# A change to a kernel

A Trainium2 kernel in Tile. Each change is traced through the code before it is run; then its result is given, and at the end why.

## The reference

~~~python
import numpy as np
import jax
import jax.numpy as jnp
def _softmax(x, axis=-1):
    return jax.nn.softmax(x, axis=axis)
def _gelu(x):
    return jax.nn.gelu(x, approximate=True)
def _silu(x):
    return jax.nn.silu(x)
def _sigmoid(x):
    return jax.nn.sigmoid(x)
def _layernorm(x, axis=-1, eps=1e-05):
    m = jnp.mean(x, axis=axis, keepdims=True)
    v = jnp.var(x, axis=axis, keepdims=True)
    return (x - m) / jnp.sqrt(v + eps)
def _scatter_add(tgt, idx, src, axis=0):
    return tgt.at[idx].add(src)
def _segment_sum(src, seg, n):
    return jax.ops.segment_sum(src, seg, n)
kernel_name = 'mk_adaln_d1_jaxref_r4_bd6188'
def setup_inputs(seed: int=0):
    np.random.seed(seed)
    _w = jnp.asarray
    def _L0_attn_setup():
        import jax, jax.numpy as jnp
        import numpy as np
        D_MODEL = 256
        N_HEADS = 16
        SEQ_LEN = 512
        BATCH = 4
        D_HEAD = D_MODEL // N_HEADS
        key = jax.random.key(seed)
        ks = jax.random.split(key, 5)
        s = 1.0 / np.sqrt(D_MODEL)
        x = jax.random.normal(ks[0], (BATCH, SEQ_LEN, D_MODEL), dtype=jnp.float32)
        W_qkv = jax.random.uniform(ks[1], (3 * D_MODEL, D_MODEL), jnp.float32, -s, s)
        b_qkv = jax.random.uniform(ks[2], (3 * D_MODEL,), jnp.float32, -s, s)
        W_o = jax.random.uniform(ks[3], (D_MODEL, D_MODEL), jnp.float32, -s, s)
        b_o = jax.random.uniform(ks[4], (D_MODEL,), jnp.float32, -s, s)
        return {'x': x, 'W_qkv': W_qkv, 'b_qkv': b_qkv, 'W_o': W_o, 'b_o': b_o}
    _L0_attn_in = _L0_attn_setup()
    def _L0_ffn_setup():
        import jax, jax.numpy as jnp
        import numpy as np
        D_MODEL, D_FF, N_EXPERTS, TOP_K = (256, 512, 8, 2)
        B, S = (2, 512)
        key = jax.random.key(seed)
        k1, k2, k3, k4 = jax.random.split(key, 4)
        scale = 0.02
        return {'x': jax.random.normal(k1, (B, S, D_MODEL), dtype=jnp.float32), 'gate_w': jax.random.normal(k2, (D_MODEL, N_EXPERTS), dtype=jnp.float32) * scale, 'w1': jax.random.normal(k3, (N_EXPERTS, D_MODEL, D_FF), dtype=jnp.float32) * scale, 'w2': jax.random.normal(k4, (N_EXPERTS, D_FF, D_MODEL), dtype=jnp.float32) * scale}
    _L0_ffn_in = _L0_ffn_setup()
    _L0_c = _w((lambda *s: np.random.randn(*s).astype(np.float32) * 0.05)(4, 256))
    _L0_wmod = _w((lambda *s: np.random.randn(*s).astype(np.float32) * 0.05)(256, 6 * 256) * 256 ** (-0.5))
    _d = {'L0_attn_x': _L0_attn_in['x'], 'L0_attn_W_qkv': _L0_attn_in['W_qkv'], 'L0_attn_b_qkv': _L0_attn_in['b_qkv'], 'L0_attn_W_o': _L0_attn_in['W_o'], 'L0_attn_b_o': _L0_attn_in['b_o'], 'L0_ffn_gate_w': _L0_ffn_in['gate_w'], 'L0_ffn_w1': _L0_ffn_in['w1'], 'L0_ffn_w2': _L0_ffn_in['w2'], 'L0_c': _L0_c, 'L0_wmod': _L0_wmod}
    _x0 = _d['L0_attn_x']
    _d['L0_attn_x'] = jax.random.normal(jax.random.fold_in(jax.random.key(seed), 1), (4, 1024, 256), dtype=_x0.dtype)
    del _x0
    return _d
def reference(L0_attn_x, L0_attn_W_qkv, L0_attn_b_qkv, L0_attn_W_o, L0_attn_b_o, L0_ffn_gate_w, L0_ffn_w1, L0_ffn_w2, L0_c, L0_wmod):
    def _L0_attn_ref(x, W_qkv, b_qkv, W_o, b_o):
        import jax, jax.numpy as jnp
        import numpy as np
        D_MODEL = 256
        N_HEADS = 16
        SEQ_LEN = 512
        BATCH = 4
        D_HEAD = D_MODEL // N_HEADS
        b, t, d = x.shape
        qkv = x @ W_qkv.T + b_qkv
        qkv = qkv.reshape(b, t, 3, N_HEADS, D_HEAD)
        Q, K, V = jnp.moveaxis(qkv, 2, 0)
        Q = Q.transpose(0, 2, 1, 3)
        K = K.transpose(0, 2, 1, 3)
        V = V.transpose(0, 2, 1, 3)
        scores = jnp.einsum('bhqd,bhkd->bhqk', Q, K) / np.sqrt(D_HEAD)
        causal = jnp.triu(jnp.full((t, t), -jnp.inf, dtype=scores.dtype), k=1)
        attn = jax.nn.softmax(scores + causal, axis=-1)
        O = jnp.einsum('bhqk,bhkd->bhqd', attn, V)
        O = O.transpose(0, 2, 1, 3).reshape(b, t, d)
        return O @ W_o.T + b_o
    def _L0_ffn_ref(x, gate_w, w1, w2):
        import jax, jax.numpy as jnp
        import numpy as np
        D_MODEL, D_FF, N_EXPERTS, TOP_K = (256, 512, 8, 2)
        B, S = (2, 512)
        router_logits = jnp.einsum('bsd,de->bse', x, gate_w)
        top_logits, top_idx = jax.lax.top_k(router_logits, TOP_K)
        top_w = jax.nn.softmax(top_logits, axis=-1)
        combine = jnp.sum(jax.nn.one_hot(top_idx, N_EXPERTS, dtype=x.dtype) * top_w[..., None], axis=-2)
        h = jax.nn.silu(jnp.einsum('bsd,edf->ebsf', x, w1))
        y = jnp.einsum('ebsf,efd->ebsd', h, w2)
        out = jnp.einsum('ebsd,bse->bsd', y, combine)
        return out
    x = L0_attn_x
    mod = (_silu(L0_c) @ L0_wmod).reshape(L0_c.shape[0], 6, 1, -1)
    sa, ca, ga, sb, cb, gb = (mod[:, 0], mod[:, 1], mod[:, 2], mod[:, 3], mod[:, 4], mod[:, 5])
    ga = (2 * (ga >= 0) - 1) * jnp.maximum(jnp.abs(ga), 0.25)
    gb = (2 * (gb >= 0) - 1) * jnp.maximum(jnp.abs(gb), 0.25)
    h = _layernorm(x, axis=-1) * (1 + ca) + sa
    x = x + ga * _L0_attn_ref(h, L0_attn_W_qkv, L0_attn_b_qkv, L0_attn_W_o, L0_attn_b_o)
    h = _layernorm(x, axis=-1) * (1 + cb) + sb
    x = x + gb * _L0_ffn_ref(h, L0_ffn_gate_w, L0_ffn_w1, L0_ffn_w2)
    return x
_drawn_inputs = setup_inputs
def setup_inputs(seed=0):
    import zlib
    import numpy as np
    out = dict(_drawn_inputs(seed))
    spreads = {}
    factors = {'L0_attn_W_qkv': 7.467,
     'L0_attn_b_qkv': 8.0,
     'L0_attn_W_o': 5.903,
     'L0_attn_b_o': 21.513,
     'L0_ffn_gate_w': 4.912,
     'L0_ffn_w1': 4.274,
     'L0_ffn_w2': 4.233,
     'L0_c': 3.062,
     'L0_wmod': 3.011}
    for name, (base, spread) in spreads.items():
        noise = np.random.default_rng([zlib.crc32(name.encode()), seed]).standard_normal(out[name].shape)
        drawn = base * np.exp(spread * noise) if base else spread * noise
        out[name] = jnp.asarray(drawn.astype(out[name].dtype))
    for name, factor in factors.items():
        out[name] = (out[name] * factor).astype(out[name].dtype)
    return out
~~~

## The kernel

This version passes the check below. Parts that the changes do not touch are left out, as marked.

~~~python
from collections import deque
from contextlib import ExitStack
import concourse.bass as bass
import concourse.tile as tile
from concourse import mybir
from concourse.masks import make_identity
from concourse._compat import with_exitstack
F32 = mybir.dt.float32
I32 = mybir.dt.int32
BF16 = mybir.dt.bfloat16
AF = mybir.ActivationFunctionType
ALU = mybir.AluOpType
AX = mybir.AxisListType
PSUM = bass.MemoryType.PSUM
DRAM = bass.MemoryType.DRAM
P = 128
D = 256
NDC = D // P
H = 16
DH = D // H
HW = 32
NQD = H * HW // P
E = 8
FF = 512
NFC = FF // P
BLK = 256
RW = D + 3
# ... lines 28 to 51 stand in the diff
        t = 4 * half + i
        nc.vector.tensor_scalar(
            xn[:, i, :], x_b[:, t, :], mv[:, t, 0:1], rs[:, t : t + 1], ALU.subtract, ALU.mult
        )
    return xn
def transposed(nc, ps, xn, dc, ident, out, scale, bias):
    for i in range(4):
        nc.tensor.transpose(ps[:, i * P : (i + 1) * P], xn[:, i, dc * P : (dc + 1) * P], ident)
    nc.scalar.activation(out, ps, AF.Identity, bias=bias, scale=scale)
# ... lines 61 to 78 left out
):
    nc = tc.nc
    B, T, _ = x.shape
    NT = T // P
    NH = T // 512
    NTOK = B * T
    NB = (2 * NTOK - E) // BLK + E
    EARLY = -(-(2 * (NTOK - T) - E * (BLK - 1)) // BLK)
# ... lines 87 to 89 left out
    xpool = ctx.enter_context(tc.tile_pool(name="xpool", bufs=1))
# ... lines 91 to 96 left out
    xs = [xpool.tile([P, NT, D], F32, tag=f"x{b}", name=f"x{b}") for b in range(B)]
# ... lines 98 to 102 left out
    ident = ctile([P, P], "ident")
# ... lines 104 to 120 left out
    lower, upto = ctile([P, E, E], "lower"), ctile([P, E, E], "upto")
# ... lines 122 to 127 left out
    before, ones = ctile([P, P], "before"), ctile([P, P], "ones")
# ... lines 129 to 150 left out
    cumt = ctile([P, NT + 1, E], "cumt")
    nc.gpsimd.memset(cumt, 0.0)
    eps = ctile([P, 1], "eps")
# ... lines 154 to 157 left out
    gw = ctile([P, NDC, E], "gw")
    wq_s, wk_s = ctile([P, NDC, D], "wq_s"), ctile([P, NDC, D], "wk_s")
    with tc.tile_pool(name="setup", bufs=1) as sp, tc.tile_pool(name="setup2", bufs=2) as sp2, tc.tile_pool(
        name="setup_ps", bufs=2, space=PSUM
    ) as sps:
# ... lines 163 to 180 left out
        rest = sp.tile([B, 4, D], F32, name="rest")
        for n in range(2):
            ps_g = sps.tile([B, 512], F32, name="ps_g")
            for dc in range(NDC):
                nc.tensor.matmul(
                    ps_g, sc[:, dc, :], wm[:, dc, 512 * (n + 1) : 512 * (n + 2)],
                    start=(dc == 0), stop=(dc == NDC - 1),
                )
            nc.vector.tensor_copy(rest[:, 2 * n : 2 * n + 2, :], ps_g.rearrange("b (i d) -> b i d", d=D))
        rows = sp.tile([B, 4, D], F32, name="rows")
        g = rest[:, 0:4:3, :]
        sg = sp.tile([B, 2, D], F32, name="sg")
        nc.gpsimd.tensor_scalar(sg, g, 0.0, 2.0, ALU.is_ge, ALU.mult)
        nc.vector.scalar_tensor_tensor(g, g, -1.0, g, ALU.mult, ALU.max)
        nc.vector.tensor_scalar(g, g, 0.25, None, ALU.max)
        nc.vector.scalar_tensor_tensor(rows[:, 0:2, :], sg, -1.0, g, ALU.add, ALU.mult)
        nc.gpsimd.tensor_scalar(rows[:, 2, :], rest[:, 2, :], 1.0, None, ALU.add)
        nc.gpsimd.tensor_copy(rows[:, 3, :], rest[:, 1, :])
        nc.scalar.dma_start(out=mods, in_=rows)
    with tc.tile_pool(name="fill", bufs=1) as fp:
# ... lines 201 to 205 left out
        for rows in (blank, slots[JUNK : JUNK + BLK, :]):
            nc.scalar.dma_start(out=rows.rearrange("(p j) d -> p j d", p=P), in_=fill)
    rp = ctx.enter_context(tc.tile_pool(name="rp", bufs=1))
    route = {}
    def tmp(name, shape, dtype=F32):
        return rp.tile(shape, dtype, tag=name, name=name)
    def apart(inst, group, others, reason):
        for o in others:
            tc.declare_no_dep(inst, group=o, reason=reason)
        tc.add_to_no_dep_group(group, inst)
    def in_order(inst):
        tc.keep_in_program_order(inst)
    def route_pieces(b, misc):
        def begin():
            route["md"] = tmp("md", [P, 2, D])
            for k in range(2):
# ... lines 222 to 303 stand in the diff
            at = tmp("at", [P, NT, E])
            nc.vector.tensor_tensor(
                at, ps.rearrange("p (t e) -> p t e", e=E), ebase.unsqueeze(1).to_broadcast([P, NT, E]), ALU.add
            )
            slot = tmp("slot", [P, 2, NT])
            for k in range(2):
                nc.vector.tensor_tensor(sels[k], sels[k], at, ALU.mult)
                nc.vector.tensor_reduce(slot[:, k, :], sels[k], AX.X, ALU.add)
            route["slot"], route["sloti"] = slot, tmp("sloti", [P, 2, NT], I32)
        def send(k, t):
            hr, at = route["hr"], route["sloti"][:, k, t : t + 1]
            if t == 0:
                if k == 0:
                    in_order(nc.gpsimd.tensor_copy(hr[:, :, D].bitcast(I32), token[:, b, :]))
                    in_order(nc.gpsimd.tensor_copy(hr[:, :, D + 2], batch[:, b, :]))
                in_order(nc.gpsimd.tensor_copy(hr[:, :, D + 1], top_w[:, b, k, :]))
            in_order(nc.scalar.copy(at, route["slot"][:, k, t : t + 1]))
            sent = nc.gpsimd.indirect_dma_start(
                out=slots, out_offset=bass.IndirectOffsetOnAxis(ap=at, axis=0), in_=hr[:, t, :], in_offset=None,
            ).ins
            reason = "no two tokens have the same slot, and none has a slot of an earlier full block or a blank"
            if b < B - 1:
# ... lines 326 to 337 stand in the diff
        count = tmp("count", [P, E])
        nc.vector.tensor_copy(count, ps)
        return count
    def n_blocks(count, least, name):
        n = NTOK // BLK
        first = tmp("first_n", [P, n])
        nc.vector.tensor_scalar(first, steps, float(least), None, ALU.add)
        more = tmp("more", [P, E, n])
        nc.vector.tensor_tensor(
            more, count.unsqueeze(2).to_broadcast([P, E, n]), first.unsqueeze(1).to_broadcast([P, E, n]), ALU.is_ge
        )
        nb = tmp(name, [P, E])
        nc.vector.tensor_reduce(nb, more, AX.X, ALU.add)
        return nb
    def ends_of(nb):
        ends = tmp("ends", [P, E, E])
        nc.vector.tensor_tensor(ends, nb.unsqueeze(1).to_broadcast([P, E, E]), upto, ALU.mult)
        end = tmp("end", [P, E])
        nc.vector.tensor_reduce(end, ends, AX.X, ALU.add)
        return end
    def fill_table(table, nb, end, skip):
        n = table.shape[2]
        past = tmp("past", [P, n, E])
        nc.vector.tensor_tensor(
            past, blocks[:, 0:n].unsqueeze(2).to_broadcast([P, n, E]),
            end.unsqueeze(1).to_broadcast([P, n, E]), ALU.is_ge,
        )
        expert, first, live = tmp("expert", [P, n]), tmp("first", [P, n]), tmp("live", [P, n])
        nc.vector.tensor_reduce(expert, past, AX.X, ALU.add)
        width = tmp("width", [P, E])
        nc.vector.tensor_tensor(width, skip[:, 0:E], skip[:, 1 : E + 1], ALU.subtract)
        nc.vector.tensor_tensor(width, width, nb, ALU.add)
        nc.vector.tensor_tensor(past, past, width.unsqueeze(1).to_broadcast([P, n, E]), ALU.mult)
        nc.vector.tensor_reduce(first, past, AX.X, ALU.add)
        nc.vector.scalar_tensor_tensor(first, blocks[:, 0:n], skip[:, 0:1], first, ALU.add, ALU.subtract)
        nc.vector.tensor_scalar(first, first, float(BLK), None, ALU.mult)
        nc.vector.tensor_scalar(live, expert, float(E), None, ALU.is_lt)
# ... lines 375 to 379 left out
    def early_pieces(misc):
        def ends():
            route["full"] = n_blocks(counts(misc), BLK, "full")
            route["end"] = ends_of(route["full"])
        def table():
            nc.vector.memset(taken, 0.0)
            fill_table(tables[0], route["full"], route["end"], taken)
        def rest():
            ahead = tmp("ahead", [P, E])
            nc.vector.tensor_tensor(ahead, route["end"], route["full"], ALU.subtract)
            nc.vector.tensor_scalar(ahead, ahead, -1.0, float(EARLY), ALU.mult, ALU.add)
            nc.vector.tensor_scalar(ahead, ahead, 0.0, None, ALU.max)
            nc.vector.tensor_tensor(taken[:, 0:E], ahead, route["full"], ALU.min)
            nc.vector.tensor_copy(taken[:, E : E + 1], taken[:, E - 1 : E])
        return [ends, table, rest]
    def late_table(misc):
        route["count"] = count = counts(misc)
        at = tmp("blanks", [P, E])
        nc.vector.tensor_tensor(at, count, ebase, ALU.add)
        nc.vector.tensor_copy(blank_at, at)
        nb = n_blocks(count, 1, "part")
        nc.vector.tensor_tensor(nb, nb, taken[:, 0:E], ALU.subtract)
        fill_table(tables[1], nb, ends_of(nb), taken)
# ... lines 403 to 412 left out
    def number(i, k, top, engine):
        table, at = (tables[0], i) if i < EARLY else (tables[1], i - EARLY)
# ... lines 415 to 442 left out
    def turned(xb, ps, xt):
        for dc in range(NDC):
            for j in range(NJ):
                nc.tensor.transpose(ps[:, dc, j * P : (j + 1) * P], xb[:, j, dc * P : (dc + 1) * P], ident)
        nc.vector.tensor_copy(xt, ps)
        return xt
# ... lines 449 to 475 left out
    FIRST = 2
    with ExitStack() as actx:
        def pool(name, bufs, **kw):
            return actx.enter_context(tc.tile_pool(name=name, bufs=bufs, **kw))
# ... lines 480 to 483 left out
        wgp = pool("wgp", 1)
        small = pool("small", 3)
# ... lines 486 to 499 left out
        for src, dst in ((bq, bq_s), (bk, bk_s)):
            for a in range(2):
                for j in range(4):
                    r = 64 * a + DH * j
                    nc.scalar.dma_start(out=dst[r : r + DH, :], in_=src[HW * j : HW * j + DH, a : NQD : 2])
        nc.vector.tensor_scalar(bq_s, bq_s, SCALE, None, ALU.mult)
        wv_s = load(wv.rearrange("(c p) n -> p c n", p=P), [P, NDC, D], "wv_s")
        bv_s = load(bv.partition_broadcast(P), [P, D], "bv_s", nc.scalar)
        for b in range(1, B):
            nc.sync.dma_start(out=xs[b], in_=x_view[b])
# ... lines 510 to 513 left out
        bo_s = load(wo[DH : DH + 1, :].to_broadcast([P, D]), [P, D], "bo_s")
        nc.sync.dma_start(out=gw, in_=gate_w.rearrange("(c p) e -> p c e", p=P))
        NU = B * NQD
        vaug = [None] * 2
        vaug[B % 2] = atile([P, NT, H, HW], f"vaug{B % 2}")
# ... lines 519 to 521 left out
        vaug[(B - 1) % 2] = atile([P, NT, H, HW], f"vaug{(B - 1) % 2}")
# ... lines 523 to 526 left out
        for i in range(3):
            nc.gpsimd.memset(qTs[i], 0.0)
            nc.scalar.copy(kTs[i], extra.to_broadcast([P, T]))
        unused = atile([P, 512], "unused")
        zrows = dnp.tile([4, T], F32, tag="zrows", name="zrows")
        nc.sync.dma_start(out=zrows, in_=qTs[0][0:4, :])
        st = {}
        def bank(name):
            return ps_sc.tile([P, 512], F32, tag="sc", name=name)
        def misc():
# ... lines 537 to 543 stand in the diff
                    if dc == 0:
                        st["xn", b] = normalized(nc, xnp, xs[b], *st["ln", b], half, "a")
                    transposed(
                        nc, misc(), st["xn", b], dc, ident,
                        st["hT", b][:, dc, half * 512 : (half + 1) * 512],
                        scale1[:, dc, b : b + 1], modT[:, dc, b : b + 1],
                    )
                return run
            out = [piece(h, dc) for h in range(NH) for dc in range(NDC)]
            return [lambda f=out[0]: (begin(), f())] + out[1:]
        def v_pieces(b):
            def piece(t):
                def run():
                    ps = misc()
                    for dc in range(NDC):
                        nc.tensor.matmul(
                            ps[:, 0:D], st["hT", b][:, dc, t * P : (t + 1) * P], wv_s[:, dc, :],
                            start=(dc == 0), stop=(dc == NDC - 1),
                        )
                    nc.vector.tensor_tensor(
                        vaug[b % 2][:, t, :, 0:DH],
                        ps[:, 0:D].rearrange("p (h d) -> p h d", d=DH),
                        bv_s.rearrange("p (h d) -> p h d", d=DH),
                        ALU.add,
                    )
                return run
            return [piece(t) for t in range(NT)]
        def qk_pieces(b, c):
            def piece(which, part):
                def run():
                    if part == 0:
                        st[which, b, c] = qkc.tile([P, T], F32, tag=which, name=which)
                    w = wq_s if which == "qc" else wk_s
                    cols = slice(part * 256, (part + 1) * 256)
                    ps = misc()[:, 0:256]
                    for dc in range(NDC):
                        nc.tensor.matmul(
                            ps, w[:, dc, c * P : (c + 1) * P], st["hT", b][:, dc, cols],
                            start=(dc == 0), stop=(dc == NDC - 1),
                        )
                    bias, scale = (bq_s, SCALE) if which == "qc" else (bk_s, 1.0)
                    nc.scalar.activation(
                        st[which, b, c][:, cols], ps, AF.Identity, bias=bias[:, c : c + 1], scale=scale
                    )
                return run
            return [piece(w, part) for part in range(T // 256) for w in ("qc", "kc")]
        def spread(u):
            def run():
                b, qd = divmod(u, NQD)
                nc.sync.dma_start(out=qTs[u % 3][DH : P : HW, :], in_=zrows)
                for src, dst in ((st["qc", b, qd // 2], qTs[u % 3]), (st["kc", b, qd // 2], kTs[u % 3])):
                    for j in range(4):
                        r = 64 * (qd % 2) + DH * j
                        nc.sync.dma_start(out=dst[HW * j : HW * j + DH, :], in_=src[r : r + DH, :])
# ... lines 598 to 601 left out
        def m_step(u, i, j):
            qt, kb = m_steps[i]
            half = qt // 4
# ... lines 605 to 612 left out
            if not last:
                if ("mf", u) not in st:
                    st["mf", u] = mxp.tile([P, 4, 4], F32, tag="mf", name="mf")
                nc.vector.tensor_reduce(st["mf", u][:, j, qt - 4 : qt - 3], ps, AX.X, ALU.max)
                return
            if ("mx", u, half) not in st:
                st["mx", u, half] = mxp.tile([P, 4, 4], F32, tag="mx", name="mx")
# ... lines 620 to 624 left out
        def max_rows(u, half):
            def run():
                ps = misc()[0:16, 0:P]
                nc.tensor.transpose(ps, st["mx", u, half].rearrange("p j i -> p (j i)"), ident)
                rows = mxp.tile([16, P], F32, tag="rows", name="rows")
                nc.scalar.copy(rows, ps)
                nc.sync.dma_start(
                    out=qTs[u % 3][DH : P : HW, half * 512 : (half + 1) * 512], in_=rows
                )
# ... lines 634 to 646 left out
        def weigh(i, scores):
            qb, kt = s_steps[i]
            n = 512 - max(0, kt - 4 * qb) * P
            if kt >= 4 * qb:
                for ps in scores:
                    nc.tensor.matmul(ps[:, 0:P], qmask, unit, start=False, stop=True)
            return [exponential(ps, n) for ps in scores]
# ... lines 654 to 657 left out
        def av_step(u, i, pts):
            b, qd = divmod(u, NQD)
            qb, kt = s_steps[i]
            r0 = max(0, kt - 4 * qb) * P
            if kt == 0:
                st["av"] = ps_av.tile([P, 512], F32, tag="av", name="av")
            av = st["av"]
            for j in range(4):
                nc.tensor.matmul(
                    av[HW * j : HW * (j + 1), r0:512], vaug[b % 2][:, kt, 4 * qd + j, :],
# ... lines 668 to 673 left out
            nc.scalar.copy(ot, av)
            if ("oc", b, qd // 2) not in st:
                st["oc", b, qd // 2] = ocp.tile([P, T], F32, tag="oc", name="oc")
            oc = st["oc", b, qd // 2]
            at = 64 * (qd % 2)
            sums = nrm.tile([P, 16], F32, tag="sums", name="sums")
            nc.sync.dma_start(out=sums, in_=ot[DH : P : HW, :])
# ... lines 681 to 683 left out
            def invert():
                in_order(nc.vector.reciprocal(sums, sums))
                inv = dnp.tile([4, 512], F32, tag="inv", name="inv")
                nc.sync.dma_start(out=inv.rearrange("j (c i) -> (j c) i", i=16), in_=sums)
                rec = nrm.tile([P, 512], F32, tag="rec", name="rec")
                nc.sync.dma_start(
                    out=rec[at : at + 64, :], in_=inv.unsqueeze(1).to_broadcast([4, DH, 512])
                )
                st["rec", u, qb] = rec
            def divide():
                rec = st.pop(("rec", u, qb))
                nc.gpsimd.tensor_tensor(
# ... lines 696 to 713 stand in the diff
                    ps = misc()
                    for c in range(2):
                        nc.tensor.matmul(
                            ps[:, 0:D], st["oc", b, c][:, t * P : (t + 1) * P], st["wg", b][:, c, :],
                            start=(c == 0), stop=(c == 1),
                        )
                    nc.vector.tensor_tensor(xs[b][:, t, :], xs[b][:, t, :], ps[:, 0:D], ALU.add)
                    if t % 4 == 3:
                        at = slice(t - 3, t + 1)
                        begun = nc.sync.dma_start(out=out_view[b, :, at, :], in_=xs[b][:, at, :]).ins
                        if b < B - 1:
                            apart(begun, "begun", ("begun",), "each token is written once")
                        else:
                            others = "begun", "begun last", *(f"block{i}" for i in range(FIRST))
                            apart(begun, "begun last", others, "the first blocks have no tokens of the last batch")
                return run
            return [piece(t) for t in range(NT)]
        for f in (
            ln_pieces(0) + qk_pieces(0, 0) + [spread(0)] + qk_pieces(0, 1)
# ... lines 733 to 739 left out
        first = [{} for _ in range(FIRST)]
        def first_pieces():
            def load(i):
                w = xs[1 + i].rearrange("p t d -> p (t d)")
                kc = qkc.tile([P, T], F32, tag="kc", name="kc")
                xb = kc[:, 0 : NJ * RW].rearrange("p (j d) -> p j d", d=RW)
                fetch_rows(i, xb)
                half = NDC * FF
                wa, wb = load_weights(
                    i, w[:, 0:half].rearrange("p (c f) -> p c f", f=FF),
                    w[:, half : 2 * half].rearrange("p (c d) -> p c d", d=D),
                )
                first[i].update(xb=xb, wa=wa, wb=wb)
            def prepare(i):
                if i == 0:
                    h = st["first hs"] = htp.tile([P, NDC, T], F32, tag="hT", name="hT")
                    for k in range(FIRST):
                        first[k]["hs"] = h[:, k, :].rearrange("p (c n) -> p c n", n=BLK)
                    for name in ("xt", "y"):
                        qc = qkc.tile([P, T], F32, tag="qc", name="qc")
                        for k in range(FIRST):
                            first[k][name] = qc[:, 512 * k : 512 * (k + 1)].rearrange("p (a n) -> p a n", n=BLK)
                f = first[i]
                share = mxp.tile([P, 4, 4], F32, tag="mf", name="mf")[:, 0:NJ, 0:B]
                gs = xs[0][:, B + NJ * i : B + NJ * (i + 1), :]
# ... lines 765 to 775 stand in the diff
        def first_answer(i):
            f = first[i]
            ps = misc().rearrange("p (j d) -> p j d", d=D)
# ... lines 779 to 785 stand in the diff
            for k, f in enumerate(av_step(*av)):
                soon.append((step + 3 + 2 * k, f))
        for u in range(NU):
            b, qd = divmod(u, NQD)
            if u + 2 < NU:
                spread(u + 2)()
            if qd == 0 and b + 1 < B:
                st["rest"] = ln_pieces(b + 1) + qk_pieces(b + 1, 0), v_pieces(b + 1) + qk_pieces(b + 1, 1)
            if b + 1 < B:
                one, two = st["rest"]
# ... lines 796 to 813 stand in the diff
                    if u + 1 < NU:
                        m_step(u + 1, i, (j + 2) % 4)
                    if j % 2:
                        pts.extend(weigh(i, scores[j - 1 :]))
                    if j == 1 and pending is not None:
                        finish(pending)
                if u + 1 < NU and m_steps[i] == (4, 0):
                    todo.appendleft(max_rows(u + 1, 0))
                pending = u, i, pts
                while soon and soon[0][0] <= step:
# ... lines 824 to 830 stand in the diff
                todo.popleft()()
            if u + 1 < NU:
                todo.appendleft(max_rows(u + 1, 1))
        finish(pending)
        late = wo_pieces(B - 1)
        for f in late[: NT // 2]:
            f()
        first_hidden(0)
        invert, divide = (f for _, f in soon)
# ... lines 840 to 843 left out
        for f in late[NT // 2 :]:
            f()
        first_answer(1)
    with ExitStack() as ectx:
        def pool(name, bufs, **kw):
            return ectx.enter_context(tc.tile_pool(name=name, bufs=bufs, **kw))
        AHEAD = 3
        LOADED = FIRST + E
# ... lines 852 to 861 left out
        w1_s = kept.tile([P, E, NDC, FF], F32, name="w1_s")
        w2_s = kept.tile([P, E, NFC, D], F32, name="w2_s")
        def misc():
            return ps_x.tile([P, 512], F32, tag="x", name="ps_r")
# ... lines 866 to 869 left out
                return xb, *load_weights(i, *weights())
            return xb, lambda: number(i, 0, E - 1, mybir.EngineType.Activation), None
        def weights():
            wa = wp.tile([P, NDC, FF], F32, tag="wa", name="wa")
            return wa, wp.tile([P, NFC, D], F32, tag="wb", name="wb")
        def copied(number):
            e = number()
            wa, wb = weights()
# ... lines 878 to 884 stand in the diff
                sends.popleft()()
        fetched = deque(fetch(i) for i in range(FIRST, FIRST + AHEAD))
        ready, last = None, None
        for i in range(FIRST, NB + 2):
            if i == EARLY - AHEAD:
                while sends:
                    sends.popleft()()
            if i < NB:
                xb, wa, wb = fetched.popleft()
                if i >= LOADED:
                    wa, wb = copied(wa)
                xt = turned(
                    xb, ps_x.tile([P, NDC, BLK], F32, tag="x", name="ps_x"),
                    xtp.tile([P, NDC, BLK], F32, tag="xt", name="xt"),
                )
                gs = gates_of(
                    xb, gp.tile([P, NJ, B], F32, tag="share", name="share"),
                    gp.tile([P, NJ, D], F32, tag="gs", name="gs"),
                )
                new = xt, xb, wa, wb, gs
            send_on()
            if i + AHEAD < NB:
                fetched.append(fetch(i + AHEAD))
            if i - FIRST < E:
                e = E - 1 - (i - FIRST)
# ... lines 910 to 927 left out
def kernel(**inputs):
# ... lines 929 to 958 left out
    for name, v in laid.items():
        v = np.ascontiguousarray(v)
        arrays[f"in_{name}_dram"] = v
        args.append(
            nc.dram_tensor(f"in_{name}_dram", v.shape, mybir.dt.from_np(v.dtype), kind="ExternalInput").ap()
        )
    args.append(nc.dram_tensor("out_0_dram", laid["x"].shape, F32, kind="ExternalOutput").ap())
# ... lines 966 to 969 left out
~~~

## The check

Each version is built for the chip and then run in the instruction-level simulator with its race detector on. The run must end, and the outputs must be finite and agree with the reference within bounds. A version can fail by a data race, a semaphore race, a deadlock, NaN or inf, wrong values, a read of memory that it has not written, or a refusal by the build. The simulator fills memory that was never written with NaN and refuses most reads of bytes that still belong to an earlier tile. Tile gives a tile its slot at its first write; tiles of one tag take their slots in the order in which the code first writes them, while other ready work may be reordered; a deadlock over slots is found when the kernel is built.

## Change 1, to the kernel above

~~~diff
--- before.py
+++ after.py
@@ -28,24 +28,25 @@
 EPS = 1e-5
 MASKED = -(2.0**127)
 SCALE = 1.0 / DH**0.5
-def layer_norm_stats(nc, pool, x_b, eps, tag):
+def layer_norm_pieces(nc, pool, x_b, eps, tag):
     nt = x_b.shape[1]
     mv = pool.tile([P, nt, 2], F32, tag=f"mv{tag}", name=f"mv{tag}")
-    for t in range(nt):
+    rs = pool.tile([P, nt], F32, tag=f"rs{tag}", name=f"rs{tag}")
+    def stats(t):
         st = pool.tile([P, 6], F32, tag=f"st{tag}", name=f"st{tag}")
         nc.vector.bn_stats(st, x_b[:, t, :])
         nc.vector.bn_aggr(mv[:, t, :], st)
-    ve = pool.tile([P, nt], F32, tag=f"ve{tag}", name=f"ve{tag}")
-    nc.vector.tensor_scalar(ve, mv[:, :, 1], EPS, None, ALU.add)
-    rs = pool.tile([P, nt], F32, tag=f"rs{tag}", name=f"rs{tag}")
-    nc.scalar.activation(rs, mv[:, :, 1], AF.Sqrt, bias=eps)
-    nc.vector.reciprocal(rs, rs)
-    nw = pool.tile([P, nt], F32, tag=f"nw{tag}", name=f"nw{tag}")
-    nc.vector.tensor_tensor(nw, rs, rs, ALU.mult)
-    nc.vector.tensor_tensor(nw, nw, ve, ALU.mult)
-    nc.vector.tensor_scalar(nw, nw, -0.5, 1.5, ALU.mult, ALU.add)
-    nc.vector.tensor_tensor(rs, rs, nw, ALU.mult)
-    return mv, rs
+    def inverse():
+        ve = pool.tile([P, nt], F32, tag=f"ve{tag}", name=f"ve{tag}")
+        nc.vector.tensor_scalar(ve, mv[:, :, 1], EPS, None, ALU.add)
+        nc.scalar.activation(rs, mv[:, :, 1], AF.Sqrt, bias=eps)
+        nc.vector.reciprocal(rs, rs)
+        nw = pool.tile([P, nt], F32, tag=f"nw{tag}", name=f"nw{tag}")
+        nc.vector.tensor_tensor(nw, rs, rs, ALU.mult)
+        nc.vector.tensor_tensor(nw, nw, ve, ALU.mult)
+        nc.vector.tensor_scalar(nw, nw, -0.5, 1.5, ALU.mult, ALU.add)
+        nc.vector.tensor_tensor(rs, rs, nw, ALU.mult)
+    return (mv, rs), [lambda t=t: stats(t) for t in range(nt)] + [inverse]
 def normalized(nc, pool, x_b, mv, rs, half, tag):
     xn = pool.tile([P, 4, D], F32, tag=f"xn{tag}", name=f"xn{tag}")
     for i in range(4):
@@ -222,82 +223,81 @@
                 nc.sync.dma_start(out=route["md"][:, k, :], in_=mods[b, 2 + k, :].partition_broadcast(P))
             route["hr"] = tmp("hr", [P, NT, RW])
             route["lg"] = tmp("lg", [P, NT, E])
-            route["ln"] = layer_norm_stats(nc, rp, xs[b], eps, "b")
-        def rows(half):
-            def run():
-                mv, rs = route["ln"]
-                for i in range(4):
-                    t = 4 * half + i
-                    row = route["hr"][:, t, 0:D]
-                    nc.vector.scalar_tensor_tensor(
-                        row, xs[b][:, t, :], mv[:, t, 0:1], route["md"][:, 0, :], ALU.subtract, ALU.mult
+            route["ln"], route["ln_pieces"] = layer_norm_pieces(nc, rp, xs[b], eps, "b")
+        def ln(*ks):
+            for k in ks:
+                route["ln_pieces"][k]()
+        def row(t):
+            mv, rs = route["ln"]
+            r = route["hr"][:, t, 0:D]
+            in_order(nc.vector.scalar_tensor_tensor(
+                r, xs[b][:, t, :], mv[:, t, 0:1], route["md"][:, 0, :], ALU.subtract, ALU.mult
+            ))
+            nc.vector.scalar_tensor_tensor(r, r, rs[:, t : t + 1], route["md"][:, 1, :], ALU.mult, ALU.add)
+        def turned(half, dc):
+            if dc == 0:
+                route["h2T"] = tmp("h2T", [P, NDC, 512])
+            ps = misc()
+            for i in range(4):
+                nc.tensor.transpose(
+                    ps[:, i * P : (i + 1) * P], route["hr"][:, 4 * half + i, dc * P : (dc + 1) * P], ident
+                )
+            nc.scalar.copy(route["h2T"][:, dc, :], ps)
+        def logits(half):
+            ps = misc()
+            for i in range(4):
+                for dc in range(NDC):
+                    nc.tensor.matmul(
+                        ps[:, i * E : (i + 1) * E], route["h2T"][:, dc, i * P : (i + 1) * P], gw[:, dc, :],
+                        start=(dc == 0), stop=(dc == NDC - 1),
                     )
-                    nc.vector.scalar_tensor_tensor(
-                        row, row, rs[:, t : t + 1], route["md"][:, 1, :], ALU.mult, ALU.add
-                    )
-            return run
-        def turned(half, dc):
-            def run():
-                if dc == 0:
-                    route["h2T"] = tmp("h2T", [P, NDC, 512])
-                ps = misc()
-                for i in range(4):
-                    nc.tensor.transpose(
-                        ps[:, i * P : (i + 1) * P], route["hr"][:, 4 * half + i, dc * P : (dc + 1) * P], ident
-                    )
-                nc.scalar.copy(route["h2T"][:, dc, :], ps)
-            return run
-        def logits(half):
-            def run():
-                ps = misc()
-                for i in range(4):
-                    for dc in range(NDC):
-                        nc.tensor.matmul(
-                            ps[:, i * E : (i + 1) * E], route["h2T"][:, dc, i * P : (i + 1) * P], gw[:, dc, :],
-                            start=(dc == 0), stop=(dc == NDC - 1),
-                        )
-                nc.vector.tensor_copy(
-                    route["lg"][:, 4 * half : 4 * half + 4, :],
-                    ps[:, 0 : 4 * E].rearrange("p (i e) -> p i e", e=E),
-                )
-            return run
-        def choose():
+            nc.vector.tensor_copy(
+                route["lg"][:, 4 * half : 4 * half + 4, :],
+                ps[:, 0 : 4 * E].rearrange("p (i e) -> p i e", e=E),
+            )
+        def compare():
             lg = route["lg"]
             other = lg.unsqueeze(2).to_broadcast([P, NT, E, E])
             own = lg.unsqueeze(3).to_broadcast([P, NT, E, E])
-            gt, eq = tmp("gt", [P, NT, E, E]), tmp("eq", [P, NT, E, E])
-            nc.vector.tensor_tensor(gt, other, own, ALU.is_gt)
-            nc.vector.tensor_tensor(eq, other, own, ALU.is_equal)
-            nc.vector.tensor_tensor(eq, eq, lower.unsqueeze(1).to_broadcast([P, NT, E, E]), ALU.mult)
+            route["gt"], route["eq"] = tmp("gt", [P, NT, E, E]), tmp("eq", [P, NT, E, E])
+            in_order(nc.vector.tensor_tensor(route["gt"], other, own, ALU.is_gt))
+            nc.vector.tensor_tensor(route["eq"], other, own, ALU.is_equal)
+        def count():
+            gt, eq = route["gt"], route["eq"]
+            in_order(nc.vector.tensor_tensor(eq, eq, lower.unsqueeze(1).to_broadcast([P, NT, E, E]), ALU.mult))
             nc.vector.tensor_tensor(gt, gt, eq, ALU.add)
-            rank = tmp("rank", [P, NT, E])
-            nc.vector.tensor_reduce(rank, gt, AX.X, ALU.add)
-            sels, tops = [], []
-            for k in range(2):
-                s = tmp(f"sel{k}", [P, NT, E])
-                nc.vector.tensor_scalar(s, rank, float(k), None, ALU.is_equal)
-                pr = tmp("pr", [P, NT, E])
-                nc.vector.tensor_tensor(pr, s, lg, ALU.mult)
-                top = tmp(f"top{k}", [P, NT])
-                nc.vector.tensor_reduce(top, pr, AX.X, ALU.add)
-                sels.append(s)
-                tops.append(top)
-            route["sels"] = sels
-            ex = tmp("ex", [P, NT])
+        def ranks():
+            route["rank"] = tmp("rank", [P, NT, E])
+            in_order(nc.vector.tensor_reduce(route["rank"], route["gt"], AX.X, ALU.add))
+            route["sels"], route["tops"] = [None] * 2, [None] * 2
+            select(0)
+        def select(k):
+            route["sels"][k] = s = tmp(f"sel{k}", [P, NT, E])
+            in_order(nc.vector.tensor_scalar(s, route["rank"], float(k), None, ALU.is_equal))
+            pr = tmp("pr", [P, NT, E])
+            nc.vector.tensor_tensor(pr, s, route["lg"], ALU.mult)
+            route["tops"][k] = top = tmp(f"top{k}", [P, NT])
+            nc.vector.tensor_reduce(top, pr, AX.X, ALU.add)
+        def second():
+            select(1)
+            tops = route["tops"]
+            route["ex"] = ex = tmp("ex", [P, NT])
             nc.vector.tensor_tensor(ex, tops[1], tops[0], ALU.subtract)
             nc.scalar.activation(ex, ex, AF.Exp)
-            wa = tmp("wa", [P, NT])
-            nc.vector.tensor_scalar(wa, ex, 1.0, None, ALU.add)
+        def shares():
+            ex, wa = route["ex"], tmp("wa", [P, NT])
+            in_order(nc.vector.tensor_scalar(wa, ex, 1.0, None, ALU.add))
             nc.vector.reciprocal(top_w[:, b, 0, :], wa)
             nc.vector.tensor_tensor(top_w[:, b, 1, :], top_w[:, b, 0, :], ex, ALU.mult)
+            route["both"] = tmp("both", [P, NT, E])
+            nc.vector.tensor_tensor(route["both"], route["sels"][0], route["sels"][1], ALU.add)
+        def sums():
+            if b > 0:
+                in_order(nc.vector.tensor_copy(cumt[:, 0, :], cumt[:, NT, :]))
+            for t in range(NT):
+                nc.vector.tensor_tensor(cumt[:, t + 1, :], cumt[:, t, :], route["both"][:, t, :], ALU.add)
         def place():
-            sels = route["sels"]
-            both = tmp("both", [P, NT, E])
-            nc.vector.tensor_tensor(both, sels[0], sels[1], ALU.add)
-            if b > 0:
-                nc.vector.tensor_copy(cumt[:, 0, :], cumt[:, NT, :])
-            for t in range(NT):
-                nc.vector.tensor_tensor(cumt[:, t + 1, :], cumt[:, t, :], both[:, t, :], ALU.add)
+            sels, both = route["sels"], route["both"]
             ps = misc()[:, 0 : NT * E]
             nc.tensor.matmul(ps, before, both.rearrange("p t e -> p (t e)"), start=True, stop=False)
             nc.tensor.matmul(ps, ones, cumt[:, 0:NT, :].rearrange("p t e -> p (t e)"), start=False, stop=True)
@@ -326,12 +326,21 @@
                 apart(sent, "sent", ("sent",), reason)
             else:
                 apart(sent, "last", ("sent", "last", "early", "blanks"), reason)
-        def together(*fs):
-            return lambda: [f() for f in fs]
-        return [
-            together(begin, rows(0)), turned(0, 0), turned(0, 1), together(logits(0), rows(1)),
-            turned(1, 0), turned(1, 1), logits(1), choose, together(place, lambda: send(0, 0)),
-        ] + [lambda k=k, t=t: send(k, t) for k in range(2) for t in range(NT) if (k, t) != (0, 0)]
+        work = [
+            (begin,), (ln, 0, 1), (ln, 2, 3), (ln, 4, 5), (ln, 6, 7), (ln, NT),
+            (row, 0), (row, 1), (row, 2), (row, 3), (row, 4, turned, 0, 0), (row, 5, turned, 0, 1),
+            (row, 6, logits, 0), (row, 7), (turned, 1, 0), (turned, 1, 1), (logits, 1), (compare,),
+            (count,), (ranks,), (second,), (shares,), (sums,), (place,),
+        ]
+        return [piece_of(w) for w in work], [lambda k=k, t=t: send(k, t) for k in range(2) for t in range(NT)]
+    def piece_of(words):
+        calls = []
+        for w in words:
+            if callable(w):
+                calls.append((w, []))
+            else:
+                calls[-1][1].append(w)
+        return lambda: [f(*a) for f, a in calls]
     def counts(misc):
         ps = misc()[:, 0:E]
         nc.tensor.matmul(ps, ones, cumt[:, NT, :], start=True, stop=True)
@@ -537,7 +546,9 @@
             return bank("ps_mi")
         def ln_pieces(b):
             def begin():
-                st["ln", b] = layer_norm_stats(nc, small, xs[b], eps, "a")
+                st["ln", b], pieces = layer_norm_pieces(nc, small, xs[b], eps, "a")
+                for f in pieces:
+                    f()
                 st["hT", b] = htp.tile([P, NDC, T], F32, tag="hT", name="hT")
             def piece(half, dc):
                 def run():
@@ -696,18 +707,20 @@
                     oc[at : at + 64, cols], oc[at : at + 64, cols], rec[at : at + 64, :], ALU.mult
                 )
             return [invert, divide]
-        def gated_wo(b):
-            def run():
-                ga = wgp.tile([P, D], F32, tag="ga", name="ga")
+        def gate_pieces(b):
+            def begin():
+                st["ga"] = ga = wgp.tile([P, D], F32, tag="ga", name="ga")
                 nc.sync.dma_start(out=ga, in_=mods[b, 0, :].partition_broadcast(P))
                 st["wg", b] = wgp.tile([P, 2, D], F32, tag="wg", name="wg")
-                nc.gpsimd.tensor_tensor(
+            def weigh():
+                ga = st["ga"]
+                in_order(nc.gpsimd.tensor_tensor(
                     st["wg", b], wo_s, ga.unsqueeze(1).to_broadcast([P, 2, D]), ALU.mult
-                )
+                ))
                 nc.gpsimd.tensor_tensor(ga, bo_s, ga, ALU.mult)
-                for t in range(NT):
-                    nc.gpsimd.tensor_tensor(xs[b][:, t, :], xs[b][:, t, :], ga, ALU.add)
-            return run
+            def add(t):
+                in_order(nc.gpsimd.tensor_tensor(xs[b][:, t, :], xs[b][:, t, :], st["ga"], ALU.add))
+            return [begin, weigh] + [lambda t=t: add(t) for t in range(NT)]
         def wo_pieces(b):
             def piece(t):
                 def run():
@@ -765,11 +778,9 @@
                 f["xt"] = turned(f["xb"], misc().rearrange("p (c n) -> p c n", n=BLK), f["xt"])
                 f["gs"] = gates_of(f["xb"], share, gs)
             def loads():
-                rest()
                 for i in range(FIRST):
                     load(i)
-            ends, table, rest = early_pieces(misc)
-            return [ends, table, loads, lambda: None] + [lambda i=i: prepare(i) for i in range(FIRST)]
+            return [*early_pieces(misc), loads, lambda: None] + [lambda i=i: prepare(i) for i in range(FIRST)]
         def first_hidden(i):
             f = first[i]
             hidden(f["xt"], f["wa"], lambda: misc().rearrange("p (c n) -> p c n", n=BLK), f["hs"])
@@ -779,7 +790,7 @@
             answered(i, f["xb"], f["hs"], f["wb"], f["gs"], ps, f["y"])
         todo = deque([max_rows(0, 1)])
         soon = deque()
-        sends = deque()
+        gates, choices, sends = deque(), deque(), deque()
         pending = None
         step = 0
         def finish(av):
@@ -796,18 +807,23 @@
                 todo.extend((one[:10], one[10:], two[:10], two[10:])[qd])
             if qd == 1 and 0 < b < B - 1:
                 todo.extend(wo_pieces(b - 1))
-            if qd == 2:
-                gated_wo(b)()
+            if qd == 2 and b < B - 1:
+                gates.extend(gate_pieces(b))
             if u == NU - 2:
                 for k in range(B):
                     nc.sync.dma_start(out=gb[:, k, :], in_=mods[k, 1, :].partition_broadcast(P))
             if qd == 2 and 0 < b < B - 1:
-                sends = deque(route_pieces(b - 1, misc))
+                choices, sends = map(deque, route_pieces(b - 1, misc))
             for i in range(len(s_steps)):
                 if (b, qd, i) == (B - 1, 0, 7):
                     todo.extend(wo_pieces(b - 1))
-                if (b, qd, i) == (B - 1, 1, 5):
-                    sends = deque(route_pieces(b - 1, misc) + first_pieces())
+                if (b, qd, i) == (B - 1, 1, 2):
+                    choices, sends = map(deque, route_pieces(b - 1, misc))
+                    ends, table, rest, *loads = first_pieces()
+                    choices.extend((ends, table, rest))
+                    sends.extend(loads)
+                if (b, qd, i) == (B - 1, 1, 4):
+                    gates.extend(gate_pieces(b))
                 pts, scores = [], []
                 for j in range(4):
                     scores.append(s_step(u, i, j))
@@ -824,7 +840,13 @@
                     soon.popleft()[1]()
                 if todo:
                     todo.popleft()()
-                if sends:
+                if gates:
+                    gates.popleft()()
+                sending = not choices
+                for _ in range(1 if b + 1 < B else 2):
+                    if choices:
+                        choices.popleft()()
+                if sends and sending:
                     sends.popleft()()
                 step += 1
             while b + 1 < B and len(todo) > 1:
@@ -878,7 +900,8 @@
             nc.scalar.copy(wa, w1_s[:, bass.ds(e, 1)].rearrange("p a c f -> p (a c) f"))
             nc.scalar.copy(wb, w2_s[:, bass.ds(e, 1)].rearrange("p a c d -> p (a c) d"))
             return wa, wb
-        sends = deque(route_pieces(B - 1, misc) + [lambda: late_table(misc)])
+        choices, sends = route_pieces(B - 1, misc)
+        sends = deque(choices + sends + [lambda: late_table(misc)])
         sends.extend(lambda e=e: blanks(e) for e in range(0, E, 2))
         def send_on():
             if sends:
~~~

### Trace

1. Hunks in order.
   - `layer_norm_stats` becomes `layer_norm_pieces`: `mv` and `rs` are created first, then `stats(t)` and `inverse` are returned as pieces (tags mv, rs, st, ve, nw).
   - `route_pieces`: `rows` is split into `row(t)`; `choose` into `compare`, `count`, `ranks`, `second`, `shares`; part of `place` into `sums`. State passes through `route`. Several VectorE instructions gain `in_order`.
   - The return becomes two lists, a `work` list and a list of sends; `piece_of` parses tuples.
   - `ln_pieces` runs all pieces at once (pool `small`).
   - `gated_wo` becomes `gate_pieces` (wgp tiles ga, wg; xs[b]).
   - `first_pieces` returns `rest` as a piece of its own.
   - New deques `gates` and `choices` beside `sends`; new start points (B-1,1,2) and (B-1,1,4); two choices a step in the last batch.
   - The last phase concatenates the lists for batch B-1.

2. `layer_norm_pieces`. `rs` is created early but first written by `nc.scalar.activation(rs, ...)` in `inverse`, before any `row` reads it, because `(ln, NT)` precedes `(row, 0)`. With NT = 8, index 8 of the pieces list is `inverse`. Each `stats(t)` writes its own columns of `mv`. In `ln_pieces` the calls run in the old data order. Closed by `[lambda t=t: stats(t) for t in range(nt)] + [inverse]`.

3. `piece_of` and `work`. `(row, 4, turned, 0, 0)` gives calls row(4), then turned(0, 0); integers are not callable. Turned(0, ·) reads hr tiles 0 to 3, written by row 0 to 3. Logits(0) in the row-6 piece follows turned(0,1) in the row-5 piece. Turned(1,0) follows row(7) and replaces h2T after logits(0). All names in `route` are set before use: gt and eq in `compare`, rank in `ranks`, both in `shares`, used by `sums` and `place`. `place` still creates slot and sloti. The new instructions use the old operands on the same engines, apart from moves in time. Piece count: 1 begin, 5 ln, 8 row, 2 turned, 1 logits, compare, count, ranks, second, shares, sums, place: 1+5+8+2+1+7 = 24. Sends: 2 × 8 = 16.

4. Steps per unit. NQD = 16*32/128 = 4 and T = 1024. `n = 512 - max(0, kt - 4 * qb) * P` describes causal score blocks: qb 0 has kt 0..3 and qb 1 has kt 0..7, so `s_steps` has 4 + 8 = 12 entries. Its definition is left out. A cross-check: at qd 1 of a middle batch the queue holds one max_rows left over, 2 pieces of `one[10:]`, 8 wo pieces and one max_rows added inside, which is 12 and agrees.

5. Gates. For b < 3, ten pieces run at qd 2, i = 0..9. Does a wo piece of b-1 still need the old `wg`? By step 4 todo is emptied in qd 1, and `todo.popleft()()` also stands before `gates.popleft()()`. For b = 3, wo_pieces(2) starts at (3,0,7): t 0..4 at i = 7..11; in qd 1, max_rows takes i = 0 and t 5, 6, 7 take i = 1, 2, 3. Gates begin at i = 4 and `weigh` writes wg at i = 5. The adds for xs[3] end at qd 2, i = 1, before `late`. Closed.

6. Route of batch 2 at (3,1,2). Two choices a step: i = 2 runs begin and ln 0,1; i = 3 ln 2..5; i = 4 ln 6,7 and inverse. Is xs[2] final? wo t = 6 is traced at i = 2 and t = 7 at i = 3, before ln 6,7 at i = 4. Closed by `todo.popleft()()` preceding the choices. 24 + 3 = 27 choices take 14 steps: i = 2..11 and qd 2, i = 0..3. The sends queue then has 16 + loads + an empty step + 2 prepares = 20, for 8 steps in qd 2 and 12 in qd 3: exactly 20. All are emptied before `first_hidden(0)`.

7. Route of batch 0, started at (1,2,0). Choices at one a step fill qd 2 and qd 3 of b = 1: 24. In the last of these `sending = not choices` is False, so no send goes out there. Sends run at b = 2: qd 0, twelve; qd 1, i = 0..3, four. The next assignment is at (2,2,0), so all 16 are done.

8. Route of batch 1, started at (2,2,0). Choices fill qd 2 and qd 3 of b = 2. Sends then start at (3,0,0). Are 16 finished before the queue is replaced? The lines are `if sends and sending: sends.popleft()()`, one a step; the doubled range covers choices only. qd 0 gives 12, qd 1 i = 0 and i = 1 give 2, total 14. At the top of i = 2, `choices, sends = map(deque, route_pieces(b - 1, misc))` binds new deques. The `while b + 1 < B and len(todo) > 1` loop drains only todo, and the printed loop body has no other pop of sends. The last two entries, send(1, 6) and send(1, 7) of batch 1, are discarded. Before the change all 24 of its pieces ended at (2,3,11), so nothing was lost.

9. Effect. `sums` and `place` of batch 1 did run, so `cumt` counts those 256 token choices and gives them slots. Their rows in DRAM `slots` get no write: the printed fill covers `blank` and `slots[JUNK : JUNK + BLK, :]`. The body of `blanks` is left out; its start `blank_at` is count plus ebase, thus past all counted tokens. It cannot be assumed to fill these holes.

10. Who reads them first? `early_pieces` counts batches 0..2 and `fill_table(tables[0], ...)` names full blocks; `load(i)` calls `fetch_rows(i, xb)` for blocks 0 and 1. An expert gets on average 2048/8 = 256 rows per batch, so its second block of 256 is mostly batch 1 rows; the holes there would be about 32 rows, though the number depends on the routing. If neither block 0 nor 1 has a hole, a later block of the same experts does, since every counted slot lies in some fetched block. The row read carries features, weight, batch and the int32 token in column D, none of them ever written. The fetch thus takes never-written DRAM bytes, NaN in the simulator, and the token then serves as an index further on (scatter lines left out).

11. Remaining places. In the last phase `sends = deque(choices + sends + [...])` joins two lists, legal, and is drained at `i == EARLY - AHEAD`. The reuse of `hr`, `sloti` and `lg` by batch 2 comes after the traced sends of batch 1 and is ordered by Tile. The body of `tc.keep_in_program_order` is not printed; in the diff it is put on instructions in the order in which their data flows, and no cycle shows.

12. Weighing. The one fault found is the loss of two sends of batch 1, which rests on counts and not on the schedule. Its first consequence should be a fetch of slot rows that nothing wrote; NaN later on, or finite wrong values should the holes have been filled in unseen lines, come behind it. The forecast is a read of never-written memory.

Verdict before the run: it reads memory that it has not written, or goes out of bounds (chance of passing: 5 in 100).

### Result

The version produced NaN or inf.

~~~text
NonfiniteError: slots_63 has 7252 nan elements, 10.9375%
~~~

## Trying a fix

Step 8 found it: rebinding `sends` at (B-1, 1, 2) drops batch 1's `send(1, 6)` and `send(1, 7)`. The 7252 NaNs of `slots_63` are 28 rows of RW = 259, or 10.9375% of 256 rows. Both sends must run before `begin` replaces `route["hr"]`, so draining there suits.

~~~diff
--- before.py
+++ after.py
@@ -819,4 +819,6 @@
                     todo.extend(wo_pieces(b - 1))
                 if (b, qd, i) == (B - 1, 1, 2):
+                    while sends:
+                        sends.popleft()()
                     choices, sends = map(deque, route_pieces(b - 1, misc))
                     ends, table, rest, *loads = first_pieces()
~~~

The drain issues the two leftover sends while `route` still holds batch 1's `hr`, `slot` and `sloti`, so every counted slot gets its row. The 27 choices and 20 later sends keep their steps and end at (3, 3, 11). No tile is added, and the order on the shared tags stays sends before `begin`. The remaining risk is a race in the moved pieces that the NaN hid. Chance of passing: 90 in 100.

The patched version passed the check.

The run confirms that the two dropped sends were the fault, and no other one shows; the patched version was not run on a chip. The patch cures it: each counted choice of batch 1 has its send traced before `begin` is called. It gives up only the one-a-step spacing of those two sends. The step counts rest on the left-out `s_steps`. The rebinding at qd 2 has no drain, but by step 7 it finds the queue empty.

## Why change 1 failed

The deciding rule comes from the code: each choice that `cumt` counts needs its send, since the tables name its slot whether or not a row was written. Before the change the route of batch 1 took 24 steps and ended at (2,3,11), ahead of the line that replaces the queue. A chip would be harmed (not run): it would read stale DRAM rows as features and token indices.

The trace in hindsight. Step 8 decided it, and the passing run with only a drain added bears it out. Step 12 is false in ranking: "NaN later on" should "come behind it", but the message reports NaN in `slots_63` itself. Step 10's "about 32 rows" was an average, and the block reported had fewer. Step 9's doubt over `blanks` is answered for the read that was reported: its rows were still NaN then. The calls of `blanks` are queued after the sends of batch 3. Steps 4 and 9 rested on left-out lines, the twelve entries of `s_steps` and the body of `blanks`. The counts of steps 3, 6 and 7 hold.

To carry over. When a change alters how many steps a queue of pieces needs, or where its name is bound to a new queue, count the steps until that line, for every batch, and check that nothing is left in the old queue or that what is left still runs.
